# A change to a kernel

A Trainium2 kernel in raw Bass. Each change is traced through the code before it is run; then its result is given, and at the end why.

## The inputs

From the reference program:

~~~python
kernel_name = 'mk_conv_seq_d1_conv_nchw64_949f32'
~~~

The reference program's inputs, by name, type and shape:

~~~text
x: float32 [8, 64, 161, 400]
L0_conv_log_dt: float32 [161]
L0_conv_log_A_real: float32 [161, 32]
L0_conv_A_imag: float32 [161, 32]
L0_conv_C_re: float32 [161, 32]
L0_conv_C_im: float32 [161, 32]
L0_conv_Dskip: float32 [161]
L0_conv_Wout: float32 [322, 161]
L0_conv_bout: float32 [322]
L0_conv_w0: float32 [1, 64, 161, 1]
L0_conv_b0: float32 [1, 64, 161, 1]
L0_conv_w1: float32 [1, 64, 161, 1]
L0_conv_b1: float32 [1, 64, 161, 1]
L0_conv_Wg: float32 [64, 64, 1, 1]
L0_conv_bg: float32 [64]
L0_conv_Wi: float32 [64, 64, 1, 1]
L0_conv_bi: float32 [64]
L0_conv_Wc: float32 [64, 64, 3, 1]
L0_conv_bc: float32 [64]
~~~

## The kernel

This version passes the check below. Parts that the changes do not touch are left out, as marked.

~~~python
from contextlib import ExitStack
import concourse.bass as bass
from concourse import mybir
F32 = mybir.dt.float32
F32R = mybir.dt.float32r
BF16 = mybir.dt.bfloat16
ACT = mybir.ActivationFunctionType
ALU = mybir.AluOpType
AX = mybir.AxisListType
P = 128
B, C, F, T = 8, 64, 161, 400
NS = 32
PAIRS = (F + 1) // 2
GP = 4
NG = -(-PAIRS // GP)
PER_B = T // P
TAIL = T - PER_B * P
NCHUNK = B * PER_B
XSLOTS = 7
XUNITS = [(0, 2), (2, 2), (4, 3)]
OSLOTS = 3
H0 = 128
HR = F - H0
KR = 3 * HR + 2
LG = 4
NLG = C // LG
NSUB = C // 2
O2 = 2 * F
NTOT = C * F
SPLITS = [(0, 0), (0, 1), (0, 2), (1, 0), (1, 1), (2, 0)]
NSP = len(SPLITS)
K_MEAN, K_STD, K_ONE = 0, NSP, 2 * NSP
WIN = P - 32
LN1, LN2 = 10, 5
LN = LN1 + LN2
EARLY = 6
VSLOTS = 4
SLAG = 3
LEAD = 2
TWO_PI = 6.283185307179586
assert TAIL * B == P and NG % XSLOTS == 0 and NG % OSLOTS == 0
def pairs_of(g):
    return min(GP, PAIRS - g * GP)
def freqs_of(g):
    return min(2 * GP, F - g * 2 * GP)
def conv_seq_program(nc, x, log_dt, log_A_real, A_imag, C_re, C_im, Dskip, Wout, bout, w0, b0, w1, b1,
                     Wg, bg, Wi, bi, Wc, bc, out):
    ctx = ExitStack()
    with ctx:
        def sb(name, shape, dt=F32):
            return ctx.enter_context(nc.sbuf_tensor(name, shape, dt))
        def sem(name):
            return ctx.enter_context(nc.semaphore(name))
# ... lines 54 to 58 left out
        parts = sb("parts", [P, 8, GP * P], F32R)
        def groups_in(at, n):
            return parts[:, at:at + n, :].rearrange("p s (i t) -> p s i t", i=GP)
        zh, zl = groups_in(0, 2), groups_in(2, 2)
        zrT = groups_in(4, 2)
        vh, vl = groups_in(0, VSLOTS), groups_in(VSLOTS, VSLOTS)
        OEND = OSLOTS * GP * P
        turn = sb("turn", [P, OEND + 12 * F // 2 + 2 * LG * KR])
        def piece(at, pattern, **sizes):
            n = 1
            for v in sizes.values():
                n *= v
            return turn[:, at:at + n].rearrange(pattern, **sizes)
        zr = piece(OEND + 4 * F, "p (s c k) -> p s c k", s=2, c=LG, k=KR)
        sig = piece(OEND, "p (s c f) -> p s c f", s=2, c=2, f=F)
        glu = [piece(at, "p (c f) -> p c f", c=2, f=F)
               for at in (OEND + 2 * LG * KR + 4 * F, 0)]
        x1c = piece(0, "p (s n t) -> p s n t", s=2, n=GP, t=P)
        gate = piece(2 * GP * P, "p (s w) -> p s w", s=2, w=GP * P)
        oring = piece(0, "p (s n t) -> p s n t", s=OSLOTS, n=GP, t=P)
        vw = piece(OEND, "p (s n t) -> p s n t", s=2, n=GP, t=P)
# ... lines 80 to 87 left out
        half = sb("half", [P, 1])
        Lsrc = sb("Lsrc", [P, 224], BF16)
        Lt = sb("Lt", [P, 4, P], BF16)
        G = sb("G", [P, PAIRS, P])
        Wib = sb("Wib", [P, P])
        Wh = sb("Wh", [P, O2], F32R)
        Wl = sb("Wl", [P, O2], F32R)
        Wr = sb("Wr", [KR, O2], F32R)
        Wself_h, Wself_l = sb("Wself_h", [P, P], F32R), sb("Wself_l", [P, P], F32R)
        Wprev_h, Wprev_l = sb("Wprev_h", [P, P], F32R), sb("Wprev_l", [P, P], F32R)
        Rg = sb("Rg", [P, (NG // 4) * GP * P + P * pairs_of(NG - 1)], BF16)
        Rw = sb("Rw", [P, GP * P], BF16)
        w1c = sb("w1c", [P, PAIRS])
# ... lines 101 to 103 left out
        ps = ctx.enter_context(nc.psum_tensor("ps", [P, 8, 512], F32))
        zf = z[:, :, :].rearrange("p a b -> p (a b)")
        xf = x1[:, :, :].rearrange("p a b -> p (a b)")
        used = {"x": 0, "z": 0}
        def scratch(where, a, b=None):
            n = a * (b or 1)
            at = used[where]
            used[where] += n
            assert used[where] <= C * F
            piece = (xf if where == "x" else zf)[:, at:at + n]
            return piece.rearrange("p (a b) -> p a b", a=a) if b else piece
# ... lines 115 to 124 left out
        w0c, b0c, b1c = (scratch("x", PAIRS) for _ in range(3))
        WgL, WiL, WgT = scratch("x", P), scratch("x", P), scratch("x", C)
        WcL, WcT = scratch("x", 6 * C), scratch("x", 3, C)
        WoL, WoR, boL, bc2 = scratch("x", 3, F), scratch("x", 3, KR), scratch("x", 3), scratch("x", 1)
        Gb = scratch("z", GP, P)
        mA, mB, mI = scratch("z", P + WIN), scratch("z", P + WIN), scratch("z", P)
        one1 = scratch("z", 2)
        Wself, Wprev = scratch("x", P), scratch("x", P)
        bg1, bi1 = scratch("x", C), scratch("x", C)
        bgrow, birow = scratch("x", 2 * GP, C), scratch("x", 2 * GP, C)
# ... lines 135 to 138 left out
        kdram = nc.dram_tensor("kdram", [F, C * C], F32, kind="Internal").ap()
        xtail = nc.dram_tensor("xtail", [C * F, P], F32, kind="Internal").ap()
# ... lines 141 to 143 left out
        s_kd = sem("s_kd")
# ... lines 145 to 152 left out
        s_rows = sem("s_rows")
        s_wT = sem("s_wT")
        s_gb = sem("s_gb")
        s_gbu = sem("s_gbu")
        s_rg = sem("s_rg")
        s_rgev = sem("s_rgev")
        s_ob = sem("s_ob")
# ... lines 160 to 180 left out
        s_LT = sem("s_LT")
        s_Lt = sem("s_Lt")
        s_x1T = sem("s_x1T")
        s_x1c = sem("s_x1c")
        s_gw = sem("s_gw")
        s_gate = sem("s_gate")
        s_v = sem("s_v")
# ... lines 188 to 195 left out
        s_oev = sem("s_oev")
        s_st = [sem(f"s_st{i}") for i in range(OSLOTS)]
        OEV = 1
        def conv_bank(g):
            return g % 2 if g in (2, 3) else 2 + g % 2
        block = ctx.enter_context(nc.Block())
        def unit_of(g):
            return [u for u, (slot, n) in enumerate(XUNITS) if slot <= g % XSLOTS < slot + n][0]
        def x_landed(j, g):
            return j * (32 * (NG // XSLOTS)) + 32 * (g // XSLOTS + 1)
        def out_halves(g):
            q0, n = g * GP, pairs_of(g)
            return [(max(q0, 1), n - (q0 == 0)), (q0, n)]
        def stored(j, groups, slot, tail):
            a_chunk = 32 * (NG // OSLOTS)
            mine = [sum(n for _, n in out_halves(i)) if tail else 2 for i in range(slot, NG, OSLOTS)]
            return j * a_chunk + OEV + 16 * sum(mine[:groups])
        @block.sync
        def _(sp):
            def halves(dst, src):
                sp.dma_start(dst[:, 0, :], src[0:P, :]).then_inc(s_par, 16)
                sp.dma_start(dst[0:HR, 1, :], src[P:F, :]).then_inc(s_par, 16)
            sp.wait_ge(s_zero, 1)
            for dst, src in ((lAr, log_A_real), (Aim, A_imag), (Cr, C_re), (Ci, C_im)):
                halves(dst, src)
            for dst, src in ((ldt, log_dt), (dsk, Dskip)):
                col = src.rearrange("(h a) -> h a", a=1)
                sp.dma_start(dst[:, 0:1], col[0:P, :]).then_inc(s_par, 16)
                sp.dma_start(dst[0:HR, 1:2], col[P:F, :]).then_inc(s_par, 16)
            for dst, src in ((WgL, Wg), (WiL, Wi)):
                for h in range(2):
# ... lines 227 to 242 left out
            def load_x(src, start, row, u, r, j):
                slot, n = XUNITS[u]
                g = r * XSLOTS + slot
                nf = sum(freqs_of(g + i) for i in range(n))
                sp.wait_ge(s_xt, NG * j + g + n)
                dst = xring[:, slot:slot + n, :, :].rearrange("p s m t -> p (s m) t")
                for h in range(2):
                    m = (nf + 1 - h) // 2
                    part = bass.AP(src.tensor, start + (2 * GP * g + h) * row, [[F * row, C], [2 * row, m], [1, P]])
                    sp.dma_start(dst[64 * h:64 * h + 64, 0:m, :], part).then_inc(s_x[u], 16)
# ... lines 253 to 274 left out
            for s in range(OSLOTS):
                sp.wait_ge(s_st[s], stored(NCHUNK, NG // OSLOTS, s, True))
        @block.gpsimd
        def _(pool):
            done = [0]
            def step(ins):
                done[0] += 1
                ins.then_inc(s_pset, 1)
                pool.wait_ge(s_pset, done[0])
            step(pool.memset(ident[:, :], 0.0))
            step(pool.affine_select(out=ident[:, :], in_=ident[:, :], compare_op=ALU.not_equal, fill=1.0,
                                    base=0, pattern=[[-1, P]], channel_multiplier=1))
            step(pool.tensor_copy(identb[:, :], ident[:, :]))
            step(pool.memset(half[:, :], 0.5))
            pool.wait_ge(s_ready, 1)
            def chunk(j):
                def low(i):
                    pool.wait_ge(s_zhi, NLG * j + i + 1)
                    pool.tensor_tensor(zr[:, (i + 1) % 2, :, HR:2 * HR], z[:, LG * i:LG * i + LG, H0:F],
                                       zr[:, (i + 1) % 2, :, 0:HR], ALU.subtract).then_inc(s_zr, 1)
                def add(s):
                    pool.wait_ge(s_glu, NSUB * j + s + 1)
                    dst = x1[:, 0:F, 2 * s:2 * s + 2]
                    pool.tensor_tensor(dst, dst, glu[s % 2].rearrange("p c f -> p f c"),
                                       ALU.add).then_inc(s_add, 1)
                low(0)
                low(1)
                for i in range(NLG):
                    if i + 2 < NLG:
                        low(i + 2)
                    add(2 * i)
                    add(2 * i + 1)
                for at in (0, LN1):
                    pool.wait_ge(s_ln, LN * j + at + 2)
                    pool.tensor_tensor(std[:, :], var_n[:, :], half[:, :], ALU.pow).then_inc(s_std, 1)
                for g in range(NG):
                    n = pairs_of(g)
                    pool.wait_ge(s_vh, NG * j + g + 1)
                    pool.tensor_tensor(vl[:, g % VSLOTS, 0:n, :], vw[:, g % 2, 0:n, :],
                                       vh[:, g % VSLOTS, 0:n, :].bitcast(F32), ALU.subtract).then_inc(s_vl, 1)
            with pool.Fori(0, NCHUNK + 1) as j:
                chunk(j)
        @block.scalar
        def _(act):
# ... lines 319 to 326 left out
            def gelu(j, g):
                nf = freqs_of(g)
                act.wait_ge(s_conv, NG * j + g + 1)
                act.activation(z[:, :, 2 * GP * g:2 * GP * g + nf],
                               ps[:, conv_bank(g), 0:C * nf].rearrange("p (h l) -> p l h", h=nf),
                               ACT.Gelu).then_inc(s_gelu, 1)
            def x_tokens(j, g):
                nf = freqs_of(g)
                act.wait_ge(s_xt, NG * j + g + 1 + XSLOTS)
                act.activation(xf[:, 2 * GP * C * g:2 * GP * C * g + C * nf], ps[:, 6 + g % 2, 0:C * nf],
                               ACT.Copy).then_inc(s_xtev, 1)
            def store(b, k, g):
                j = NCHUNK if b is None else b * PER_B + k
                act.wait_ge(s_oev, NG * j + g + 1 + OEV)
                for h, (q, n) in enumerate(out_halves(g)):
                    src = oring[64 * h:64 * h + 64, g % OSLOTS, q - GP * g:q - GP * g + n, :]
                    f0 = 2 * q - 1 + h
                    if b is not None:
                        dst = bass.AP(out.tensor, b * (C * F * T) + k * P + f0 * T, [[F * T, C], [2 * T, n], [1, P]])
                        act.dma_start(dst, src).then_inc(s_st[g % OSLOTS], 16)
                        continue
                    for i in range(n):
                        dst = bass.AP(out.tensor, (f0 + 2 * i) * T + PER_B * P,
                                      [[F * T, C], [C * F * T, B], [1, TAIL]])
                        act.dma_start(dst, src[:, i, :].rearrange("c (b t) -> c b t", b=B))\
                           .then_inc(s_st[g % OSLOTS], 16)
            def mixing(j, still=None):
                def sigmoid(s):
                    act.wait_ge(s_y, NSUB * j + s + 1)
                    if s >= 2:
                        act.wait_ge(s_glu, NSUB * j + s - 1)
                    bank = 6 - 2 * (s % 2)
                    act.activation(sig[:, s % 2, :, :], ps[:, bank:bank + 2, F:O2], ACT.Sigmoid).then_inc(s_sig, 1)
                def last_parts(i):
                    if i >= 2:
                        act.wait_ge(s_rT, NLG * j + i - 1)
                    src = z[:, LG * i:LG * i + LG, H0:F]
                    if i == 0:
                        act.wait_ge(s_gelu, NG * j + NG)
                    act.activation(zr[:, (i + 1) % 2, :, 0:HR].bitcast(F32R), src, ACT.Copy)
                    act.activation(zr[:, (i + 1) % 2, :, 2 * HR:3 * HR], src, ACT.Copy).then_inc(s_zhi, 1)
                last_parts(0)
                act.wait_ge(s_vl, NG * j + OEV)
                last_parts(1)
                for i in range(NLG + 1):
                    if i < NLG:
                        act.wait_ge(s_zT, NLG * j + i + 1)
                        if i >= 2:
                            act.wait_ge(s_y, NSUB * j + 2 * i - 2)
                        act.activation(zh[:, i % 2, :, :], ps[:, 2 + i % 2, :].rearrange("p (l t) -> p l t", l=LG),
                                       ACT.Copy).then_inc(s_zh, 1)
                        act.wait_ge(s_rT, NLG * j + i + 1)
                        act.activation(zrT[0:KR, i % 2, :, :],
                                       ps[0:KR, i % 2, :].rearrange("p (l t) -> p l t", l=LG),
                                       ACT.Copy).then_inc(s_zrT, 1)
                        if i + 2 < NLG:
                            last_parts(i + 2)
                    if still and i < SLAG:
                        store(*still, NG - SLAG + i)
                    if i >= 1:
                        sigmoid(2 * i - 2)
                        sigmoid(2 * i - 1)
            def gating(j):
                def x1_copy(g):
                    n = pairs_of(g)
                    act.wait_ge(s_x1T, NG * j + g + 1)
                    if g >= 2:
                        act.wait_ge(s_gw, NG * j + g - 1)
                    act.activation(x1c[:, g % 2, 0:n, :], ps[:, g % 2, 0:P * n].rearrange("p (n t) -> p n t", n=n),
                                   ACT.Copy).then_inc(s_x1c, 1)
                def gate_of(q):
                    w = C * freqs_of(q)
                    act.wait_ge(s_gw, NG * j + q + 1)
                    if q >= 2:
                        act.wait_ge(s_v, NG * j + q - 1)
                    act.activation(gate[:, q % 2, 0:w], ps[:, 4 + q % 2, 0:w], ACT.Sigmoid,
                                   scale=rstd[:, 0:1]).then_inc(s_gate, 1)
                for s in range(OSLOTS):
                    act.wait_ge(s_st[s], stored(j, 0, s, False))
                x1_copy(0)
                x1_copy(1)
                for g in range(2, NG + 2):
                    if g < NG:
                        x1_copy(g)
                    gate_of(g - 2)
            def last_phase(b, k):
                j = NCHUNK if b is None else b * PER_B + k
                early = EARLY if b is not None else 0
                def high(g):
                    n = pairs_of(g)
                    act.wait_ge(s_vw, NG * j + g + 1)
                    if g >= VSLOTS:
                        act.wait_ge(s_o, NG * j + g - VSLOTS + 2)
                    act.activation(vh[:, g % VSLOTS, 0:n, :], vw[:, g % 2, 0:n, :], ACT.Copy).then_inc(s_vh, 1)
                for g in range(early):
                    gelu(j + 1, g)
                for g in range(NG):
                    high(g)
                    if early and g >= 1:
                        x_tokens(j + 1, g - 1)
                    if early <= g + LEAD - 1 < NG and early:
                        gelu(j + 1, g + LEAD - 1)
                    if g >= SLAG:
                        store(b, k, g - SLAG)
                if early:
                    x_tokens(j + 1, NG - 1)
                if b is None:
                    for g in range(NG - SLAG, NG):
                        store(b, k, g)
# ... lines 436 to 448 left out
        def _(pe):
# ... lines 450 to 461 left out
                pe.matmul(ps[:, 4, 2 * i:2 * i + 2], pmask[0:1, i, :], one1[0:1, :], start=True, stop=True)
            pe.matmul(ps[:, 5, :], mI[0:1, :], birow[0:1, :, :].rearrange("p a b -> p (a b)"), start=True,
                      stop=True).then_inc(s_wT, 1)
            for s in range(-(-NG // 4)):
                groups = range(4 * s, min(4 * s + 4, NG))
                if s >= 2:
                    pe.wait_ge(s_rgev, s - 1)
                for g in groups:
                    n = pairs_of(g)
                    o = ps[:, 6 + s % 2, 0:P * n]
                    at = WIN - 32 * (g % 4)
                    pe.wait_ge(s_gb, g + 1)
                    pe.matmul(o, mA[:, at:at + P], G[:, GP * g:GP * g + n, :].rearrange("p a b -> p (a b)"),
                              start=(g == groups[0]), stop=False, skip_group_check=True)
                    pe.matmul(o, mB[0:1, at:at + P], bgrow[0:1, 0:2 * n, :].rearrange("p a b -> p (a b)"),
                              start=False, stop=False, skip_group_check=True)
                    pe.matmul(o, mB[:, at:at + P], Gb[:, 0:n, :].rearrange("p a b -> p (a b)"),
                              start=False, stop=(g == groups[-1]), skip_group_check=True).then_inc(s_gbu, 1)
            pe.matmul(ps[:, 0, 0:PAIRS], Wself[:, :], b1c, start=True, stop=False, skip_group_check=True)
            pe.matmul(ps[:, 0, 1:PAIRS], Wprev[:, :], b1c[:, 0:PAIRS - 1], start=False, stop=True,
                      skip_group_check=True).then_inc(s_ob, 1)
            pe.wait_ge(s_ready, 1)
            def s4d(j, g):
                pe.wait_ge(s_t, 2 * NG * j + 2 * g + 2)
                pe.wait_ge(s_x[unit_of(g)], x_landed(j, g))
                if g >= 4:
                    pe.wait_ge(s_gelu, NG * j + (g - 1 if g >= 6 else g - 3))
                for i in range(pairs_of(g)):
                    ins = pe.matmul(ps[:, conv_bank(g), P * i:P * i + P], xring[:, g % XSLOTS, i, :],
                                    tring[:, g % 3, i, :], start=True, stop=True)
                ins.then_inc(s_conv, 1)
            def x_tokens(j, g):
                if g >= 2:
                    pe.wait_ge(s_xtev, NG * j + g - 1)
                for i in range(pairs_of(g)):
                    ins = pe.transpose(ps[:, 6 + g % 2, P * i:P * i + P], xring[:, g % XSLOTS, i, :], ident[:, :])
                ins.then_inc(s_xt, 1)
            def chunk(j, tail):
                pe.wait_ge(s_gelu, NG * j + NG)
                for i in range(NLG + 1):
                    if i < NLG:
# ... lines 503 to 512 left out
                        for c in range(LG):
                            ins = pe.transpose(ps[0:KR, i % 2, P * c:P * c + P], zr[:, (i + 1) % 2, c, :],
                                               ident[:, :])
                        ins.then_inc(s_rT, 1)
                    if i >= 1:
                        k = (i - 1) % 2
                        pe.wait_ge(s_zl, NLG * j + i)
                        for s in (2 * i - 2, 2 * i - 1):
# ... lines 521 to 524 left out
                            if s >= 2:
                                pe.wait_ge(s_glu, NSUB * j + s - 1)
                            for c in range(2):
                                o = ps[:, 6 - 2 * (s % 2) + c, 0:O2]
# ... lines 529 to 534 left out
                                ins = pe.matmul(o, zrT[0:KR, k, l, :], Wr[:, :], start=False, stop=True)
                            ins.then_inc(s_y, 1)
                early = EARLY if not tail else 0
                for g in range(min(early, 2)):
                    s4d(j + 1, g)
                pe.wait_ge(s_add, NSUB * j + NSUB)
                def x1_channels(g):
                    if g >= 2:
                        pe.wait_ge(s_x1c, NG * j + g - 1)
                    for i in range(pairs_of(g)):
                        f = 2 * (GP * g + i)
                        ins = pe.transpose(ps[:, g % 2, P * i:P * i + P], xf[:, C * f:C * f + P], ident[:, :])
                    ins.then_inc(s_x1T, 1)
                def gate_products(k):
                    pe.wait_ge(s_x1c, NG * j + k + 1)
                    if k == 0:
                        pe.wait_ge(s_glu, NSUB * j + NSUB)
                    if k >= 2:
                        pe.wait_ge(s_v, NG * j + k - 1)
                    for i in range(pairs_of(k)):
                        pe.matmul(ps[:, 4 + k % 2, P * i:P * i + P], x1c[:, k % 2, i, :], G[:, GP * k + i, :],
                                  start=(i == 0), stop=False, skip_group_check=True)
                        pe.matmul(ps[:, 6 + k % 2, P * i:P * i + P], x1c[:, k % 2, i, :], Wib[:, :],
                                  start=(i == 0), stop=False, skip_group_check=True)
                def rank_one(k):
                    w = P * pairs_of(k)
                    pe.matmul(ps[:, 4 + k % 2, 0:w], Lt[:, k % 4, :], Rg[:, GP * P * (k // 4):GP * P * (k // 4) + w],
                              start=False, stop=True, skip_group_check=True)
                    pe.matmul(ps[:, 6 + k % 2, 0:w], Lt[:, 0, :], Rw[:, 0:w],
                              start=False, stop=True, skip_group_check=True).then_inc(s_gw, 1)
                x1_channels(0)
                x1_channels(1)
                gate_products(0)
                gate_products(1)
                pe.wait_ge(s_ln, LN * j + LN1)
                for q in range(4):
                    at = WIN - 32 * q
                    ins = pe.transpose(ps[:, 0, 0:256].bitcast(BF16)[:, P * q:P * q + P],
                                       Lsrc[:, at:at + P], identb[:, :])
                ins.then_inc(s_LT, 1)
                pe.wait_ge(s_Lt, j + 1)
                rank_one(0)
# ... lines 577 to 583 left out
                def v_channels(g):
                    pe.wait_ge(s_n, NG * j + g + 1)
                    if g >= 2:
                        pe.wait_ge(s_vw, NG * j + g - 1)
                    for i in range(pairs_of(g)):
                        f = 2 * (GP * g + i)
                        ins = pe.transpose(ps[:, g % 2, P * i:P * i + P], xf[:, C * f:C * f + P], ident[:, :])
                    ins.then_inc(s_vT, 1)
                def conv(k):
                    n = pairs_of(k)
# ... lines 594 to 606 left out
                    for m, (cols, w, v) in enumerate(work):
                        ins = pe.matmul(cols, w[:, :], v.rearrange("p n t -> p (n t)"), start=(m == 0),
                                        stop=(m == len(work) - 1), skip_group_check=True)
                    ins.then_inc(s_o, 1)
                if early:
                    pe.wait_ge(s_x1c, NG * j + NG)
                for g in range(2, early - 1):
                    s4d(j + 1, g)
                if early:
# ... lines 616 to 636 left out
        def _(dve):
            done = [0]
            def step(ins):
                done[0] += 1
                ins.then_inc(s_set, 1)
                dve.wait_ge(s_set, done[0])
            def tt(o, a, b, op):
                step(dve.tensor_tensor(o, a, b, op))
            def ts(o, a, s1, s2, op0, op1=ALU.bypass):
                step(dve.tensor_scalar(o, a, s1, s2, op0, op1) if s2 is not None
                     else dve.tensor_scalar(o, a, s1, None, op0))
            def stt(o, a, s, b, op0, op1):
                step(dve.scalar_tensor_tensor(out=o, in0=a, scalar=s, in1=b, op0=op0, op1=op1))
            add, sub, mul = ALU.add, ALU.subtract, ALU.mult
            dve.memset(xf, 0.0).then_inc(s_zero, 1)
            step(dve.memset(zf, 0.0))
            step(dve.memset(tring[:, :, :, :], 0.0))
            step(dve.memset(G[:, :, :], 0.0))
            step(dve.memset(toep[64:P, PAIRS - 1, :], 0.0))
            for m in (Wib, Lsrc, w1c):
                step(dve.memset(m[:, :], 0.0))
            step(dve.memset(Lsrc[:, WIN + K_ONE:WIN + K_ONE + 3], 1.0))
            step(dve.memset(mA[:, WIN + K_MEAN:WIN + K_MEAN + NSP], -1.0))
            step(dve.memset(mB[:, WIN + K_STD:WIN + K_STD + NSP], 1.0))
            step(dve.memset(mI[:, K_ONE:K_ONE + 3], 1.0))
            step(dve.memset(one1, 1.0))
            dve.memset(ms[:, :], 0.0).then_inc(s_xt, XSLOTS)
# ... lines 664 to 773 left out
            tt(Wl[:, :], ps[:, 2, 0:O2], Wh[:, :].bitcast(F32), sub)
            step(dve.tensor_copy(Wr[:, :], ps[0:KR, 3, 0:O2]))
            step(dve.tensor_copy(pm, ps[:, 4, 0:6:2]))
            for h in range(2):
                r = slice(C * h, C * h + C)
                tt(G[r, :, r], WgT[r, :].unsqueeze(1).to_broadcast([C, PAIRS, C]),
                   w0c[r, :].unsqueeze(2).to_broadcast([C, PAIRS, C]), mul)
            def split(bank, w, dst):
                src = ps[:, bank, 0:w]
                step(dve.tensor_copy(hb[0][:, 0:w], src))
                tt(sa[:, 0:w], src, hb[0][:, 0:w], sub)
                step(dve.tensor_copy(hb[1][:, 0:w], sa[:, 0:w]))
                tt(sb_[:, 0:w], sa[:, 0:w], hb[1][:, 0:w], sub)
                step(dve.tensor_copy(hb[2][:, 0:w], sb_[:, 0:w]))
                ts(sa[:, 0:w], hb[0][:, 0:w], pm[:, 0:1], None, mul)
                stt(sc[:, 0:w], hb[1][:, 0:w], pm[:, 1:2], sa[:, 0:w], mul, add)
                return dve.scalar_tensor_tensor(out=dst, in0=hb[2][:, 0:w], scalar=pm[:, 2:3], in1=sc[:, 0:w],
                                                op0=mul, op1=add)
            step(split(5, P * GP, Rw[:, :]))
            for g in range(NG):
                n = pairs_of(g)
                if g >= 1:
                    dve.wait_ge(s_gbu, g)
                for h in range(2):
                    r = slice(C * h, C * h + C)
                    ins = dve.tensor_tensor(Gb[r, 0:n, r], WgT[r, :].unsqueeze(1).to_broadcast([C, n, C]),
                                            b0c[r, GP * g:GP * g + n].unsqueeze(2).to_broadcast([C, n, C]), mul)
                    if h == 0:
                        step(ins)
                ins.then_inc(s_gb, 1)
                if g % 4 == 3 or g == NG - 1:
                    w = P * (GP if g % 4 == 3 else n)
                    dve.wait_ge(s_gbu, g + 1)
                    split(6 + (g // 4) % 2, w, Rg[:, GP * P * (g // 4):GP * P * (g // 4) + w]).then_inc(s_rgev, 1)
                    dve.wait_ge(s_rgev, g // 4 + 1)
            dve.wait_ge(s_ob, 1)
            ts(obias[:, :], ps[:, 0, 0:PAIRS], bc2, None, add)
            step(dve.memset(zr[:, 1, :, 3 * HR:KR], 1.0))
            dve.memset(xf[:, C * F:], 0.0).then_inc(s_ready, 1)
            dve.wait_ge(s_ready, 1)
            dve.wait_ge(s_toep, 32)
            def toeplitz(j, g):
                n = pairs_of(g)
                if g >= 3:
                    dve.wait_ge(s_conv, NG * j + g - 2)
                for h in range(2):
                    dve.tensor_copy(tring[64 * h:64 * h + 64, g % 3, 0:n, 64 * h:64 * h + 64],
                                    toep[64 * h:64 * h + 64, GP * g:GP * g + n, :]).then_inc(s_t, 1)
            def chunk(j, tail):
                early = EARLY if not tail else 0
                def bn1(s):
                    dve.wait_ge(s_add, NSUB * j + s + 1)
                    dve.bn_stats(stats[:, s, :], x1[:, 0:F, 2 * s:2 * s + 2]).then_inc(s_bn1, 1)
                for i in range(NLG + 1):
                    if i < NLG:
                        dve.wait_ge(s_zh, NLG * j + i + 1)
                        if i >= 2:
                            dve.wait_ge(s_y, NSUB * j + 2 * i - 2)
                        dve.tensor_tensor(zl[:, i % 2, :, :], ps[:, 2 + i % 2, :].rearrange("p (l t) -> p l t", l=LG),
                                          zh[:, i % 2, :, :].bitcast(F32), sub).then_inc(s_zl, 1)
                    if i == 1:
                        dve.wait_ge(s_st[0], stored(j, 0, 0, False))
                    if 4 <= i < 4 + min(early, 3):
                        toeplitz(j + 1, i - 4)
                    if i >= 1:
                        for s in (2 * i - 2, 2 * i - 1):
                            dve.wait_ge(s_sig, NSUB * j + s + 1)
                            if s >= 2:
                                dve.wait_ge(s_add, NSUB * j + s - 1)
                            bank = 6 - 2 * (s % 2)
                            dve.tensor_tensor(glu[s % 2], ps[:, bank:bank + 2, 0:F], sig[:, s % 2, :, :],
# ... lines 845 to 849 left out
                at = [LN * j]
                def ln_step(ins):
                    at[0] = at[0] + 1
                    ins.then_inc(s_ln, 1)
                    dve.wait_ge(s_ln, at[0])
                def std_of(nstats, roots, meanwhile=None):
                    ln_step(dve.bn_aggr(mv[:, :], stats[:, 0:nstats, :]))
                    ln_step(dve.tensor_scalar(var_n[:, :], mv[:, 1:2], float(NTOT) / (NTOT - 1), None, mul))
                    if meanwhile:
                        meanwhile()
                    dve.wait_ge(s_std, roots)
                    ln_step(dve.tensor_scalar(ms[:, 1:2], std[:, :], 1e-8, None, add))
                    ln_step(dve.reciprocal(rstd[:, :], ms[:, 1:2]))
                dve.wait_ge(s_ready, 1)
                dve.wait_ge(s_bn1, NSUB * j + NSUB)
                std_of(NSUB, 2 * j + 1)
                ln_step(dve.tensor_copy(ms[:, 0:1], mv[:, 0:1]))
                fac = Lsrc[:, WIN:WIN + 2 * NSP].rearrange("p (m k) -> p m k", m=2)
                rest = ms[:, :]
# ... lines 869 to 878 left out
                def bn2(g):
                    dve.wait_ge(s_v, NG * j + g + 1)
                    v = xf[:, 2 * GP * C * g:2 * GP * C * g + C * freqs_of(g)]
                    dve.bn_stats(stats[:, g, :], v).then_inc(s_bn2, 1)
                for g in range(NG):
                    if early and g in (1, 2):
                        toeplitz(j + 1, g + 2)
                    w = C * freqs_of(g)
                    dve.wait_ge(s_gate, NG * j + g + 1)
                    dve.tensor_tensor(xf[:, 2 * GP * C * g:2 * GP * C * g + w], ps[:, 6 + g % 2, 0:w],
                                      gate[:, g % 2, 0:w], mul).then_inc(s_v, 1)
                    if g >= 1:
                        bn2(g - 1)
                bn2(NG - 1)
# ... lines 893 to 896 left out
                def norm(g):
                    v = xf[:, 2 * GP * C * g:2 * GP * C * g + C * freqs_of(g)]
                    dve.tensor_scalar(v, v, rstd[:, 0:1], nmr[:, 0:1], mul, add).then_inc(s_n, 1)
# ... lines 900 to 932 left out
_NAMES = ["log_dt", "log_A_real", "A_imag", "C_re", "C_im", "Dskip", "Wout", "bout", "w0", "b0", "w1", "b1",
          "Wg", "bg", "Wi", "bi", "Wc", "bc"]
def kernel(**inputs):
# ... lines 936 to 941 left out
    for name in ["x"] + ["L0_conv_" + n for n in _NAMES]:
        a = _np.ascontiguousarray(inputs[name])
        arrays[f"in_{name}_dram"] = a
        args.append(nc.dram_tensor(f"in_{name}_dram", a.shape, _mybir.dt.from_np(a.dtype),
                                   kind="ExternalInput").ap())
    out = nc.dram_tensor("out_dram", (B, C, F, T), F32, kind="ExternalOutput").ap()
# ... lines 948 to 951 left out
~~~

## The check

Each version is built for the chip and then run in the instruction-level simulator with its race detector on. The run must end, and the outputs must be finite and agree with the reference within bounds. A version can fail by a data race, a semaphore race, a deadlock, NaN or inf, wrong values, a read of memory that it has not written, or a refusal by the build. The simulator fills memory that was never written with NaN and refuses most reads of bytes that still belong to an earlier tile. The race detector takes semaphore waits and drains, with what follows from them, as order. Queue order serves between TensorE's matmuls and transposes, except in the row-tile case below; on another engine it does not order a compute instruction's write after an earlier compute instruction's read, whatever the distance. It also counts as data races, when nothing orders them, two engines on one PSUM bank and 32-partition quadrant, reads included; two matmuls from different row tiles of one tiling mode into one bank and quadrant; and two Pool instructions in which different Q7 cores both read or both write the same 16 partitions, the cores being counted from each operand's start partition. A wait on an engine's compute instruction covers its earlier compute instructions. Most reads of SBUF or PSUM bytes last written under another tensor's name are refused, padding included.

## Change 1, to the kernel above

~~~diff
--- before.py
+++ after.py
@@ -18,6 +18,7 @@
 NCHUNK = B * PER_B
 XSLOTS = 7
 XUNITS = [(0, 2), (2, 2), (4, 3)]
+GSLOTS = 3
 OSLOTS = 3
 H0 = 128
 HR = F - H0
@@ -61,6 +62,7 @@
             return parts[:, at:at + n, :].rearrange("p s (i t) -> p s i t", i=GP)
         zh, zl = groups_in(0, 2), groups_in(2, 2)
         zrT = groups_in(4, 2)
+        x1h, x1l = groups_in(0, 2), groups_in(2, 2)
         vh, vl = groups_in(0, VSLOTS), groups_in(VSLOTS, VSLOTS)
         OEND = OSLOTS * GP * P
         turn = sb("turn", [P, OEND + 12 * F // 2 + 2 * LG * KR])
@@ -73,7 +75,6 @@
         sig = piece(OEND, "p (s c f) -> p s c f", s=2, c=2, f=F)
         glu = [piece(at, "p (c f) -> p c f", c=2, f=F)
                for at in (OEND + 2 * LG * KR + 4 * F, 0)]
-        x1c = piece(0, "p (s n t) -> p s n t", s=2, n=GP, t=P)
         gate = piece(2 * GP * P, "p (s w) -> p s w", s=2, w=GP * P)
         oring = piece(0, "p (s n t) -> p s n t", s=OSLOTS, n=GP, t=P)
         vw = piece(OEND, "p (s n t) -> p s n t", s=2, n=GP, t=P)
@@ -88,8 +89,9 @@
         half = sb("half", [P, 1])
         Lsrc = sb("Lsrc", [P, 224], BF16)
         Lt = sb("Lt", [P, 4, P], BF16)
-        G = sb("G", [P, PAIRS, P])
-        Wib = sb("Wib", [P, P])
+        G = sb("G", [P, PAIRS, C])
+        gates = sb("gates", [P, 2 * GSLOTS * GP + 2, P], F32R)
+        GH, GL, WIH, WIL = 0, GSLOTS * GP, 2 * GSLOTS * GP, 2 * GSLOTS * GP + 1
         Wh = sb("Wh", [P, O2], F32R)
         Wl = sb("Wl", [P, O2], F32R)
         Wr = sb("Wr", [KR, O2], F32R)
@@ -126,8 +128,10 @@
         WgL, WiL, WgT = scratch("x", P), scratch("x", P), scratch("x", C)
         WcL, WcT = scratch("x", 6 * C), scratch("x", 3, C)
         WoL, WoR, boL, bc2 = scratch("x", 3, F), scratch("x", 3, KR), scratch("x", 3), scratch("x", 1)
-        Gb = scratch("z", GP, P)
-        mA, mB, mI = scratch("z", P + WIN), scratch("z", P + WIN), scratch("z", P)
+        Gb = zf[:, 0:PAIRS * C].rearrange("p (a b) -> p a b", a=PAIRS)
+        Wib = scratch("z", P)
+        mA, mB = ([scratch("z", P + WIN) for h in range(2)] for _ in range(2))
+        mI = scratch("z", P)
         one1 = scratch("z", 2)
         Wself, Wprev = scratch("x", P), scratch("x", P)
         bg1, bi1 = scratch("x", C), scratch("x", C)
@@ -153,7 +157,6 @@
         s_rows = sem("s_rows")
         s_wT = sem("s_wT")
         s_gb = sem("s_gb")
-        s_gbu = sem("s_gbu")
         s_rg = sem("s_rg")
         s_rgev = sem("s_rgev")
         s_ob = sem("s_ob")
@@ -181,7 +184,10 @@
         s_LT = sem("s_LT")
         s_Lt = sem("s_Lt")
         s_x1T = sem("s_x1T")
-        s_x1c = sem("s_x1c")
+        s_x1h = sem("s_x1h")
+        s_x1l = sem("s_x1l")
+        s_gh = sem("s_gh")
+        s_gl = sem("s_gl")
         s_gw = sem("s_gw")
         s_gate = sem("s_gate")
         s_v = sem("s_v")
@@ -196,6 +202,12 @@
         s_oev = sem("s_oev")
         s_st = [sem(f"s_st{i}") for i in range(OSLOTS)]
         OEV = 1
+        def gate_bank(g, m):
+            w = min(P, C * freqs_of(g))
+            banks = ps[:, 4 + 2 * (g % 2):6 + 2 * (g % 2), :].rearrange("p b (i m c) -> p (b i) m c", i=2, m=2)
+            return banks[:, 0:pairs_of(g), m, 0:w]
+        def by_pair(a, g):
+            return a.rearrange("p (n w) -> p n w", n=pairs_of(g))
         def conv_bank(g):
             return g % 2 if g in (2, 3) else 2 + g % 2
         block = ctx.enter_context(nc.Block())
@@ -297,14 +309,28 @@
                     dst = x1[:, 0:F, 2 * s:2 * s + 2]
                     pool.tensor_tensor(dst, dst, glu[s % 2].rearrange("p c f -> p f c"),
                                        ALU.add).then_inc(s_add, 1)
+                def gate_low(g):
+                    at, n = GP * (g % GSLOTS), pairs_of(g)
+                    for h in range(2):
+                        r = slice(C * h, C * h + C)
+                        pool.wait_ge(s_gh, 2 * NG * j + 2 * g + h + 1)
+                        pool.tensor_tensor(gates[r, GL + at:GL + at + n, r], G[r, GP * g:GP * g + n, :],
+                                           gates[r, GH + at:GH + at + n, r].bitcast(F32),
+                                           ALU.subtract).then_inc(s_gl, 1)
+                        pool.wait_ge(s_gl, 2 * NG * j + 2 * g + h + 1)
                 low(0)
                 low(1)
                 for i in range(NLG):
+                    if 8 <= i < 8 + GSLOTS:
+                        gate_low(i - 8)
                     if i + 2 < NLG:
                         low(i + 2)
                     add(2 * i)
                     add(2 * i + 1)
                 for at in (0, LN1):
+                    if at:
+                        for g in range(GSLOTS, NG):
+                            gate_low(g)
                     pool.wait_ge(s_ln, LN * j + at + 2)
                     pool.tensor_tensor(std[:, :], var_n[:, :], half[:, :], ALU.pow).then_inc(s_std, 1)
                 for g in range(NG):
@@ -350,6 +376,11 @@
                                       [[F * T, C], [C * F * T, B], [1, TAIL]])
                         act.dma_start(dst, src[:, i, :].rearrange("c (b t) -> c b t", b=B))\
                            .then_inc(s_st[g % OSLOTS], 16)
+            def gate_high(j, g):
+                at, n = GH + GP * (g % GSLOTS), pairs_of(g)
+                for h in range(2):
+                    r = slice(C * h, C * h + C)
+                    act.activation(gates[r, at:at + n, r], G[r, GP * g:GP * g + n, :], ACT.Copy).then_inc(s_gh, 1)
             def mixing(j, still=None):
                 def sigmoid(s):
                     act.wait_ge(s_y, NSUB * j + s + 1)
@@ -381,34 +412,38 @@
                                        ACT.Copy).then_inc(s_zrT, 1)
                         if i + 2 < NLG:
                             last_parts(i + 2)
+                    if 6 <= i < 6 + GSLOTS:
+                        gate_high(j, i - 6)
                     if still and i < SLAG:
                         store(*still, NG - SLAG + i)
                     if i >= 1:
                         sigmoid(2 * i - 2)
                         sigmoid(2 * i - 1)
             def gating(j):
-                def x1_copy(g):
+                def x1_high(g):
                     n = pairs_of(g)
                     act.wait_ge(s_x1T, NG * j + g + 1)
                     if g >= 2:
                         act.wait_ge(s_gw, NG * j + g - 1)
-                    act.activation(x1c[:, g % 2, 0:n, :], ps[:, g % 2, 0:P * n].rearrange("p (n t) -> p n t", n=n),
-                                   ACT.Copy).then_inc(s_x1c, 1)
+                    act.activation(x1h[:, g % 2, 0:n, :], ps[:, g % 2, 0:P * n].rearrange("p (n t) -> p n t", n=n),
+                                   ACT.Copy).then_inc(s_x1h, 1)
                 def gate_of(q):
                     w = C * freqs_of(q)
                     act.wait_ge(s_gw, NG * j + q + 1)
                     if q >= 2:
                         act.wait_ge(s_v, NG * j + q - 1)
-                    act.activation(gate[:, q % 2, 0:w], ps[:, 4 + q % 2, 0:w], ACT.Sigmoid,
+                    act.activation(by_pair(gate[:, q % 2, 0:w], q), gate_bank(q, 0), ACT.Sigmoid,
                                    scale=rstd[:, 0:1]).then_inc(s_gate, 1)
                 for s in range(OSLOTS):
                     act.wait_ge(s_st[s], stored(j, 0, s, False))
-                x1_copy(0)
-                x1_copy(1)
+                x1_high(0)
+                x1_high(1)
                 for g in range(2, NG + 2):
                     if g < NG:
-                        x1_copy(g)
+                        x1_high(g)
                     gate_of(g - 2)
+                    if g - 2 + GSLOTS < NG:
+                        gate_high(j, g - 2 + GSLOTS)
             def last_phase(b, k):
                 j = NCHUNK if b is None else b * PER_B + k
                 early = EARLY if b is not None else 0
@@ -462,6 +497,7 @@
                 pe.matmul(ps[:, 4, 2 * i:2 * i + 2], pmask[0:1, i, :], one1[0:1, :], start=True, stop=True)
             pe.matmul(ps[:, 5, :], mI[0:1, :], birow[0:1, :, :].rearrange("p a b -> p (a b)"), start=True,
                       stop=True).then_inc(s_wT, 1)
+            pe.wait_ge(s_gb, 2)
             for s in range(-(-NG // 4)):
                 groups = range(4 * s, min(4 * s + 4, NG))
                 if s >= 2:
@@ -470,13 +506,15 @@
                     n = pairs_of(g)
                     o = ps[:, 6 + s % 2, 0:P * n]
                     at = WIN - 32 * (g % 4)
-                    pe.wait_ge(s_gb, g + 1)
-                    pe.matmul(o, mA[:, at:at + P], G[:, GP * g:GP * g + n, :].rearrange("p a b -> p (a b)"),
+                    pe.matmul(o, mB[0][0:1, at:at + P], bgrow[0:1, 0:2 * n, :].rearrange("p a b -> p (a b)"),
                               start=(g == groups[0]), stop=False, skip_group_check=True)
-                    pe.matmul(o, mB[0:1, at:at + P], bgrow[0:1, 0:2 * n, :].rearrange("p a b -> p (a b)"),
-                              start=False, stop=False, skip_group_check=True)
-                    pe.matmul(o, mB[:, at:at + P], Gb[:, 0:n, :].rearrange("p a b -> p (a b)"),
-                              start=False, stop=(g == groups[-1]), skip_group_check=True).then_inc(s_gbu, 1)
+                    for mask, factor in ((mA, G), (mB, Gb)):
+                        for h in range(2):
+                            ins = pe.matmul(o.rearrange("p (n h c) -> p n h c", n=n, h=2)[:, :, h, :],
+                                            mask[h][:, at:at + P], factor[:, GP * g:GP * g + n, :],
+                                            start=False, stop=(g == groups[-1] and factor is Gb and h == 1),
+                                            skip_group_check=True)
+                ins.then_inc(s_rg, 1)
             pe.matmul(ps[:, 0, 0:PAIRS], Wself[:, :], b1c, start=True, stop=False, skip_group_check=True)
             pe.matmul(ps[:, 0, 1:PAIRS], Wprev[:, :], b1c[:, 0:PAIRS - 1], start=False, stop=True,
                       skip_group_check=True).then_inc(s_ob, 1)
@@ -540,28 +578,36 @@
                 pe.wait_ge(s_add, NSUB * j + NSUB)
                 def x1_channels(g):
                     if g >= 2:
-                        pe.wait_ge(s_x1c, NG * j + g - 1)
+                        pe.wait_ge(s_x1l, NG * j + g - 1)
                     for i in range(pairs_of(g)):
                         f = 2 * (GP * g + i)
                         ins = pe.transpose(ps[:, g % 2, P * i:P * i + P], xf[:, C * f:C * f + P], ident[:, :])
                     ins.then_inc(s_x1T, 1)
                 def gate_products(k):
-                    pe.wait_ge(s_x1c, NG * j + k + 1)
+                    pe.wait_ge(s_x1l, NG * j + k + 1)
+                    pe.wait_ge(s_gl, 2 * NG * j + 2 * k + 2)
                     if k == 0:
                         pe.wait_ge(s_glu, NSUB * j + NSUB)
                     if k >= 2:
                         pe.wait_ge(s_v, NG * j + k - 1)
                     for i in range(pairs_of(k)):
-                        pe.matmul(ps[:, 4 + k % 2, P * i:P * i + P], x1c[:, k % 2, i, :], G[:, GP * k + i, :],
-                                  start=(i == 0), stop=False, skip_group_check=True)
-                        pe.matmul(ps[:, 6 + k % 2, P * i:P * i + P], x1c[:, k % 2, i, :], Wib[:, :],
-                                  start=(i == 0), stop=False, skip_group_check=True)
+                        o = ps[:, 4 + 2 * (k % 2) + i // 2, 2 * P * (i % 2):2 * P * (i % 2) + 2 * P]
+                        at = GP * (k % GSLOTS) + i
+                        high = gates[:, GH + at:WIH + 1:WIH - GH - at, :]
+                        low = gates[:, GL + at:WIL + 1:WIL - GL - at, :]
+                        pe.matmul(o, x1h[:, k % 2, i, :], high, start=(i % 2 == 0), stop=False, skip_group_check=True)
+                        pe.matmul(o, x1h[:, k % 2, i, :], low, start=False, stop=False, skip_group_check=True)
+                        pe.matmul(o, x1l[:, k % 2, i, :], high, start=False, stop=False, skip_group_check=True)
                 def rank_one(k):
-                    w = P * pairs_of(k)
-                    pe.matmul(ps[:, 4 + k % 2, 0:w], Lt[:, k % 4, :], Rg[:, GP * P * (k // 4):GP * P * (k // 4) + w],
-                              start=False, stop=True, skip_group_check=True)
-                    pe.matmul(ps[:, 6 + k % 2, 0:w], Lt[:, 0, :], Rw[:, 0:w],
-                              start=False, stop=True, skip_group_check=True).then_inc(s_gw, 1)
+                    for i in range(0, pairs_of(k), 2):
+                        n = min(2, pairs_of(k) - i)
+                        o = ps[:, 4 + 2 * (k % 2) + i // 2, :].rearrange("p (i m c) -> p i m c", i=2, m=2)
+                        at = GP * P * (k // 4) + P * i
+                        pe.matmul(o[:, 0:n, 0, :], Lt[:, k % 4, :], Rg[:, at:at + P * n],
+                                  start=False, stop=False, skip_group_check=True)
+                        ins = pe.matmul(o[:, 0:n, 1, :], Lt[:, 0, :], Rw[:, 0:P * n],
+                                        start=False, stop=True, skip_group_check=True)
+                    ins.then_inc(s_gw, 1)
                 x1_channels(0)
                 x1_channels(1)
                 gate_products(0)
@@ -609,7 +655,7 @@
                                         stop=(m == len(work) - 1), skip_group_check=True)
                     ins.then_inc(s_o, 1)
                 if early:
-                    pe.wait_ge(s_x1c, NG * j + NG)
+                    pe.wait_ge(s_x1l, NG * j + NG)
                 for g in range(2, early - 1):
                     s4d(j + 1, g)
                 if early:
@@ -651,13 +697,15 @@
             dve.memset(xf, 0.0).then_inc(s_zero, 1)
             step(dve.memset(zf, 0.0))
             step(dve.memset(tring[:, :, :, :], 0.0))
-            step(dve.memset(G[:, :, :], 0.0))
+            step(dve.tensor_copy(gates[:, 0:WIH, :].rearrange("p a b -> p (a b)"), zf[:, 0:WIH * P]))
             step(dve.memset(toep[64:P, PAIRS - 1, :], 0.0))
-            for m in (Wib, Lsrc, w1c):
+            for m in (Lsrc, w1c):
                 step(dve.memset(m[:, :], 0.0))
             step(dve.memset(Lsrc[:, WIN + K_ONE:WIN + K_ONE + 3], 1.0))
-            step(dve.memset(mA[:, WIN + K_MEAN:WIN + K_MEAN + NSP], -1.0))
-            step(dve.memset(mB[:, WIN + K_STD:WIN + K_STD + NSP], 1.0))
+            for h in range(2):
+                r = slice(C * h, C * h + C)
+                step(dve.memset(mA[h][r, WIN + K_MEAN:WIN + K_MEAN + NSP], -1.0))
+                step(dve.memset(mB[h][r, WIN + K_STD:WIN + K_STD + NSP], 1.0))
             step(dve.memset(mI[:, K_ONE:K_ONE + 3], 1.0))
             step(dve.memset(one1, 1.0))
             dve.memset(ms[:, :], 0.0).then_inc(s_xt, XSLOTS)
@@ -774,10 +822,12 @@
             tt(Wl[:, :], ps[:, 2, 0:O2], Wh[:, :].bitcast(F32), sub)
             step(dve.tensor_copy(Wr[:, :], ps[0:KR, 3, 0:O2]))
             step(dve.tensor_copy(pm, ps[:, 4, 0:6:2]))
-            for h in range(2):
-                r = slice(C * h, C * h + C)
-                tt(G[r, :, r], WgT[r, :].unsqueeze(1).to_broadcast([C, PAIRS, C]),
-                   w0c[r, :].unsqueeze(2).to_broadcast([C, PAIRS, C]), mul)
+            step(dve.tensor_copy(gates[:, WIH, :], Wib))
+            tt(gates[:, WIL, :], Wib, gates[:, WIH, :].bitcast(F32), sub)
+            dve.wait_ge(s_kd, 32)
+            for dst, w in ((G[:, :, :], w0c), (Gb, b0c)):
+                dve.tensor_tensor(dst, WgT.unsqueeze(1).to_broadcast([P, PAIRS, C]),
+                                  w.unsqueeze(2).to_broadcast([P, PAIRS, C]), mul).then_inc(s_gb, 1)
             def split(bank, w, dst):
                 src = ps[:, bank, 0:w]
                 step(dve.tensor_copy(hb[0][:, 0:w], src))
@@ -790,22 +840,11 @@
                 return dve.scalar_tensor_tensor(out=dst, in0=hb[2][:, 0:w], scalar=pm[:, 2:3], in1=sc[:, 0:w],
                                                 op0=mul, op1=add)
             step(split(5, P * GP, Rw[:, :]))
-            for g in range(NG):
-                n = pairs_of(g)
-                if g >= 1:
-                    dve.wait_ge(s_gbu, g)
-                for h in range(2):
-                    r = slice(C * h, C * h + C)
-                    ins = dve.tensor_tensor(Gb[r, 0:n, r], WgT[r, :].unsqueeze(1).to_broadcast([C, n, C]),
-                                            b0c[r, GP * g:GP * g + n].unsqueeze(2).to_broadcast([C, n, C]), mul)
-                    if h == 0:
-                        step(ins)
-                ins.then_inc(s_gb, 1)
-                if g % 4 == 3 or g == NG - 1:
-                    w = P * (GP if g % 4 == 3 else n)
-                    dve.wait_ge(s_gbu, g + 1)
-                    split(6 + (g // 4) % 2, w, Rg[:, GP * P * (g // 4):GP * P * (g // 4) + w]).then_inc(s_rgev, 1)
-                    dve.wait_ge(s_rgev, g // 4 + 1)
+            for k in range(-(-NG // 4)):
+                w = P * GP if 4 * k + 3 < NG else P * pairs_of(NG - 1)
+                dve.wait_ge(s_rg, k + 1)
+                split(6 + k % 2, w, Rg[:, GP * P * k:GP * P * k + w]).then_inc(s_rgev, 1)
+                dve.wait_ge(s_rgev, k + 1)
             dve.wait_ge(s_ob, 1)
             ts(obias[:, :], ps[:, 0, 0:PAIRS], bc2, None, add)
             step(dve.memset(zr[:, 1, :, 3 * HR:KR], 1.0))
@@ -852,6 +891,11 @@
                     at[0] = at[0] + 1
                     ins.then_inc(s_ln, 1)
                     dve.wait_ge(s_ln, at[0])
+                def x1_low(g):
+                    n = pairs_of(g)
+                    dve.wait_ge(s_x1h, NG * j + g + 1)
+                    dve.tensor_tensor(x1l[:, g % 2, 0:n, :], ps[:, g % 2, 0:P * n].rearrange("p (n t) -> p n t", n=n),
+                                      x1h[:, g % 2, 0:n, :].bitcast(F32), sub).then_inc(s_x1l, 1)
                 def std_of(nstats, roots, meanwhile=None):
                     ln_step(dve.bn_aggr(mv[:, :], stats[:, 0:nstats, :]))
                     ln_step(dve.tensor_scalar(var_n[:, :], mv[:, 1:2], float(NTOT) / (NTOT - 1), None, mul))
@@ -862,7 +906,7 @@
                     ln_step(dve.reciprocal(rstd[:, :], ms[:, 1:2]))
                 dve.wait_ge(s_ready, 1)
                 dve.wait_ge(s_bn1, NSUB * j + NSUB)
-                std_of(NSUB, 2 * j + 1)
+                std_of(NSUB, 2 * j + 1, lambda: (x1_low(0), x1_low(1)))
                 ln_step(dve.tensor_copy(ms[:, 0:1], mv[:, 0:1]))
                 fac = Lsrc[:, WIN:WIN + 2 * NSP].rearrange("p (m k) -> p m k", m=2)
                 rest = ms[:, :]
@@ -883,10 +927,12 @@
                 for g in range(NG):
                     if early and g in (1, 2):
                         toeplitz(j + 1, g + 2)
+                    if g + 2 < NG:
+                        x1_low(g + 2)
                     w = C * freqs_of(g)
                     dve.wait_ge(s_gate, NG * j + g + 1)
-                    dve.tensor_tensor(xf[:, 2 * GP * C * g:2 * GP * C * g + w], ps[:, 6 + g % 2, 0:w],
-                                      gate[:, g % 2, 0:w], mul).then_inc(s_v, 1)
+                    dve.tensor_tensor(by_pair(xf[:, 2 * GP * C * g:2 * GP * C * g + w], g), gate_bank(g, 1),
+                                      by_pair(gate[:, g % 2, 0:w], g), mul).then_inc(s_v, 1)
                     if g >= 1:
                         bn2(g - 1)
                 bn2(NG - 1)
~~~

### Trace

1. The hunks in order.
- `GSLOTS = 3`; `x1h`, `x1l` alias `parts` slots 0-1 and 2-3; `x1c` goes.
- `G` shrinks to `[P, PAIRS, C]`; new F32R `gates` `[P, 26, P]`, GH=0, GL=12, WIH=24, WIL=25.
- `Gb` becomes `zf[:, 0:5184]`; `Wib`, `mA[h]`, `mB[h]` are z scratch.
- `s_gbu`, `s_x1c` go; `s_x1h`, `s_x1l`, `s_gh`, `s_gl` come; `s_rg` is used.
- `gate_bank`: views of banks 4-7; `by_pair`: a rearrange of an operand by pair.
- Pool `gate_low`; ACT `gate_high`, `x1_high`.
- PE: setup matmuls per half, `gate_products` in three passes, `rank_one` per two pairs.
- DVE: zeroing of `gates`, products into `G` and `Gb`, `split` loop, `x1_low`, `v` from `gate_bank(g, 1)`.

2. Numbers and space. PAIRS=81, NG=21, pairs_of(20)=1, freqs_of(20)=1. Per partition `G` falls from 41472 to 20736 bytes, `Wib` frees 512, `gates` adds 13312: a net fall of 7936.

3. `gate_bank` shape. `banks` is `[p, 4, 2, 128]`, pair i at bank `i // 2`, column `256*(i % 2) + 128*m`, matching `o` in `gate_products`. For g=0, w=min(128, 512)=128 against `by_pair` 4×128. For g=20, w=64 against 1×64. Both agree.

4. Strided moving operand. For at=0, `gates[:, 0:25:24]` gives slots 0, 24; at=11 gives `11:25:13`, slots 11, 24; low at=0 gives `12:26:13`, slots 12, 25. Each streams 256 columns, with F32R on both operands. `start=(i % 2 == 0)` clears each bank once; pair 1's first matmul finds clear bits and overwrites, as the Trainium skill's "PSUM — Partial Sum Buffer" states for disjoint columns. `rank_one` then accumulates; `Rw[:, 0:P*n]` for i=2 is right if `birow` repeats per frequency, and its fill is left out.

5. Does `Gb` overlap live scratch? `Gb` takes no `used["z"]`, so it covers the z scratch of lines 115-124, `Wib`, `mA`, `mB`, `mI` and `one1` unless those earlier allocations pass 5184 elements. The added `dve.wait_ge(s_kd, 32)` fits an earlier z buffer stored to `kdram`. The allocations are left out, so the overlap cannot be settled; if it reached `mA`, `Rg` would be wrong.

6. Setup matmuls. `pe.wait_ge(s_gb, 2)` covers both products. The `bgrow` matmul with start writes all `P*n` columns; the h matmuls add through masks nonzero only on rows `64h..64h+63`, which reproduces the block-diagonal sum. For s=5, groups=[20], w=128. `s_rg` counts 1..6 against `dve.wait_ge(s_rg, k + 1)`, and `s_rgev` guards bank reuse. `gates[:, 0:24]` is zeroed from `zf` after a stepped memset, so off-diagonal blocks are written; WIH and WIL are written by stepped instructions.

7. Gate slots. `s_gh` and `s_gl` each rise 2 per group, 42 per chunk, equal to `2*NG`. In `gating`, `gate_high(j, q+3)` follows `gate_of(q)`, which waited `s_gw >= NG*j+q+1`: PE has read slot q%3, high and low. Pool's earlier read of that high slot is covered because `gate_products(q)` waited `s_gl >= 2*NG*j+2q+2`. `gate_low(q+3)` waits `s_gh`, inheriting both orders. In `mixing` of chunk j+1, groups 0-2 overwrite slots of groups 18-20, after `gate_of(20)` waited `s_gw >= NG*j+21`. ACT writes `gates[r]` for h=0 and 1 on disjoint partitions. Pool's operands all start at partition `64h`, and the two halves count cores from different starts; `pool.wait_ge(s_gl, ...)` after each instruction orders them. The first `gate_low` follows `add` or `low`, which start at partition 0: h=0 starts there too and shares no tensor bytes with them.

8. Can Pool's `gate_low(3..20)` block the second `pow`? It needs `gate_high` up to group 20, issued after `gate_of(17)`, which needs `rstd` from the first `pow`, already done at at=0. The second `pow` waits `s_ln >= LN*j+12`, after the gating loop. In `mixing`, `gate_high(0)` at i=6 has no wait, and `gate_low(0)` comes at i=8. No cycle forms.

9. Does the DVE order deadlock? `x1_low(0), x1_low(1)` run after the second `ln_step`; they need `x1_high`, which needs `s_x1T` and the stores, none dependent on later DVE work. In the loop, g=0 runs `x1_low(2)`, needing `x1_high(2)`, needing `s_x1T >= 3` and `s_gw >= 1`. The printed `rank_one(0)` gives the latter. For g=1: `x1_low(3)` needs `s_x1T >= 4` and `s_gw >= 2`, before v(1) but after v(0). `gate_products(2)` needs `s_v >= 1` and `s_x1l >= 3`, both already given. A cycle arises if PE places `x1_channels(g+2)` after `gate_products(g+2)`, since that waits `s_x1l >= g+3`. The order in lines 577-583 is left out.

10. Aliasing in `parts`. `x1h` overwrites `zh`, last read by PE's mixing matmuls and DVE's `zl`; `s_x1T` comes from later PE transposes, and PE waited `s_zl`. `x1l` inherits this through `s_x1h`. For g>=2, `s_gw >= g-1` covers PE's reads of both slots, and DVE's read of `x1h(g-2)` through `s_x1l`. Later `vh` waits `s_vw`, behind `v_channels`, which follow all gating matmuls on PE; `vl` waits `s_vh`. The names share the tensor `parts`.

11. Banks 0 and 1 now have a second reader, DVE. `x1_low(g)` waits `s_x1h`, so ACT has finished; `x1_channels(g+2)` waits `s_x1l >= g+1`. The `Lsrc` transposes into bank 0 follow `gate_products(0)`, which waited `s_x1l >= 1`. The `s4d` groups 2, 3 wait `s_x1l >= NG*j+NG`. In a tail chunk, `v_channels(0)` and (1) follow `gate_products(20)` with `s_x1l >= 21`.

12. Banks 4-7. Group k uses banks 4, 5 (even) or 6, 7 (odd). ACT reads m=0 and DVE m=1 of the same banks, so order is required. v(q) waits `s_gate >= q+1`; `gate_of(q+2)` waits `s_v >= q+1`; `gate_products(k)` waits `s_v >= k-1`. For k=0 the `s_glu` wait covers the last glu reads, and k=1 follows it. After gating, group 19 holds banks 6, 7 and group 20 bank 4. Banks 6, 7 are next written by `x_tokens(j+1, 0..1)`, with no wait of their own; before the change v(20) read bank 6 and v(19) bank 7, so the last reader is now earlier. Bank 4's last reader moves from ACT's `gate_of(20)` to DVE's v(20). A `conv` output there would follow `v_channels(0)`, waiting `s_n`, which depends on `bn2(20)` and its `s_v >= 21` wait. The `conv` banks are left out.

13. `gate_of` and `x1_high` neighbours on ACT touch different tensors and banks. DVE's `x1_low(g+2)` and v(g) touch `x1l` and `xf`; v(g) overwrites `xf` of group g after its transposes through `s_gate`. Pair reads of `xf` stay within a group, except g=20, which reads zeroed padding.

14. Weighing. No printed line shows a race, a miscount or a cycle. The riskiest new access is ACT and DVE on one gate bank, closed by `dve.wait_ge(s_gate, NG * j + g + 1)` and `act.wait_ge(s_v, NG * j + q - 1)`. What stays open: on unprinted lines, the extent of `Gb` over scratch, PE's order in step 9, the `conv` banks and the fill of `birow`; and a build check on F32R operands such as `gates` or strided matmul outputs. The forecast is a pass.

Verdict before the run: it passes the check (chance of passing: 62 in 100).

### Result

The version passed the check.

## Why change 1 passed

A near version failed with a data race:

~~~text
PsumBankConflict: PSUM bank conflict (core 0): PE WRITE(ps) and the earlier PE WRITE(ps) both use PSUM bank 6, partitions 0-31, and nothing orders them: the earlier instruction is PE instruction #17 and engine PE is only synchronized with PE instructions through #15. PSUM collision: two Tensor Engine matmuls from different row tiles (stationary operands at SBUF partitions 0 and 64, tiling mode 64x128) write the same PSUM bank quadrant (partitions 0-127 and 0-127) without ordering. The PE array runs different row tiles of one tiling mode concurrently; on trn2 this is NRT error 1004 (PSUM_COLLISION) at 4 or more fp32 columns per matmul and silently wrong sums at 1-2 columns.
[cut]
~~~

From that version to this one (the hunks that bear on the fault; one other is left out):

~~~diff
--- before.py
+++ after.py
@@ -131,5 +131,6 @@
         Gb = zf[:, 0:PAIRS * C].rearrange("p (a b) -> p a b", a=PAIRS)
         Wib = scratch("z", P)
-        mA, mB, mI = scratch("z", P + WIN), scratch("z", P + WIN), scratch("z", P)
+        mA, mB = ([scratch("z", P + WIN) for h in range(2)] for _ in range(2))
+        mI = scratch("z", P)
         one1 = scratch("z", 2)
         Wself, Wprev = scratch("x", P), scratch("x", P)
@@ -507,11 +507,10 @@
                     o = ps[:, 6 + s % 2, 0:P * n]
                     at = WIN - 32 * (g % 4)
-                    pe.matmul(o, mB[0:1, at:at + P], bgrow[0:1, 0:2 * n, :].rearrange("p a b -> p (a b)"),
+                    pe.matmul(o, mB[0][0:1, at:at + P], bgrow[0:1, 0:2 * n, :].rearrange("p a b -> p (a b)"),
                               start=(g == groups[0]), stop=False, skip_group_check=True)
                     for mask, factor in ((mA, G), (mB, Gb)):
                         for h in range(2):
-                            r = slice(C * h, C * h + C)
                             ins = pe.matmul(o.rearrange("p (n h c) -> p n h c", n=n, h=2)[:, :, h, :],
-                                            mask[r, at:at + P], factor[r, GP * g:GP * g + n, :],
+                                            mask[h][:, at:at + P], factor[:, GP * g:GP * g + n, :],
                                             start=False, stop=(g == groups[-1] and factor is Gb and h == 1),
                                             skip_group_check=True)
@@ -704,6 +703,8 @@
                 step(dve.memset(m[:, :], 0.0))
             step(dve.memset(Lsrc[:, WIN + K_ONE:WIN + K_ONE + 3], 1.0))
-            step(dve.memset(mA[:, WIN + K_MEAN:WIN + K_MEAN + NSP], -1.0))
-            step(dve.memset(mB[:, WIN + K_STD:WIN + K_STD + NSP], 1.0))
+            for h in range(2):
+                r = slice(C * h, C * h + C)
+                step(dve.memset(mA[h][r, WIN + K_MEAN:WIN + K_MEAN + NSP], -1.0))
+                step(dve.memset(mB[h][r, WIN + K_STD:WIN + K_STD + NSP], 1.0))
             step(dve.memset(mI[:, K_ONE:K_ONE + 3], 1.0))
             step(dve.memset(one1, 1.0))
~~~

The most fragile place was the setup matmuls into `o = ps[:, 6 + s % 2, 0:P * n]`, now split by `h` because `G` and `Gb` lost their block-diagonal form.

The rule comes from the check, the message and the Trainium skill's "PSUM — Partial Sum Buffer": matmuls from different row tiles of one tiling mode must not write one bank and quadrant unordered. TensorE queue order does not cover them.

The near version used `mask[r, at:at + P]` and `factor[r, ...]`, 64 rows from partition 0 and then from partition 64, with no wait between. This matches "stationary operands at SBUF partitions 0 and 64, tiling mode 64x128". Bank 6 serves even `s` and is first written by this loop at `s = 0`. The pair is likely the two `mA` matmuls of `g = 0`, each 4 × 64 = 256 columns wide. Their disjoint columns did not separate them.

This version uses `mask[h][:, at:at + P]` and `factor[:, ...]`: all 128 partitions and one row tile, so queue order serves. The half is selected by data. `mA[h][r, ...]` and `mB[h][r, ...]` are set on 64 rows only, and the other rows stay zero from `step(dve.memset(zf, 0.0))`. The one-row `mB[0][0:1, ...]` matmul also starts at partition 0. Neither version was run on a chip.

The trace in hindsight. The pass was reached without testing the risk the near run exposes. Step 6 came closest: it showed that the masks reproduce the sum, but never asked about row tiles in bank 6. Step 14 ranked the gate banks riskiest instead.

Step 12, "the last reader is now earlier", is false for bank 7, which v(19) reads last both before and after the change; only bank 6 moves, from v(20) to v(19).

Steps 4 (`birow`), 5, 9, 10 and 12 rested on left-out lines. The pass settles these in the simulator: `Gb` overlaps nothing harmfully, PE's order forms no cycle, and the build accepts F32R `gates` and the strided outputs.

To carry over. When a change splits a matmul by halves of the contraction into one PSUM bank, check the start partition and row count of each stationary operand. Different row tiles of one tiling mode that write one bank and quadrant need a wait or an explicit drain between them, or separate banks or quadrants, even on disjoint columns, whereas full-height operands with zeroed rows stay in one tile.
